# A change to a kernel

A Trainium2 kernel in raw Bass. Each change is traced through the code before it is run; then its result is given, and at the end why.

## The inputs

The reference program's inputs, by name, type and shape:

~~~text
x: float32 [4, 512, 512]
ctx_512: float32 [4, 512, 128]
L0_xattn_W_k: float32 [128, 128]
L0_xattn_b_k: float32 [128]
L0_xattn_ln_gamma: float32 [512]
L0_xattn_ln_beta: float32 [512]
L0_ffn_Wg: float32 [8, 512]
L0_ffn_W1: float32 [8, 352, 512]
L0_ffn_W2: float32 [8, 352, 512]
L0_ffn_W3: float32 [8, 512, 352]
~~~

## The kernel

This version passes the check below. Parts that the changes do not touch are left out, as marked.

~~~python
from contextlib import ExitStack
import numpy as np
import concourse.bass as bass
from concourse import mybir
ALU = mybir.AluOpType
ACT = mybir.ActivationFunctionType
F32, F16, BF16, I32, U32 = mybir.dt.float32, mybir.dt.float16, mybir.dt.bfloat16, mybir.dt.int32, mybir.dt.uint32
AX = mybir.AxisListType
P = 128
B, N, D = 4, 512, 512
C = 128
E, H = 8, 352
T = B * N
TPB = N // P
G = T // P
DC = D // P
HCH = [(0, 128), (128, 128), (256, 96)]
HC = len(HCH)
TOPK = 2
NT = (TOPK * T + E * (P - 1)) // P
NQ = NT + 1
ROW = D + 4
XEPS, SEPS = 1e-5, 1e-6
# ... lines 24 to 30 stand in the diff
def wait(eng, sem, value):
# ... lines 32 to 38 stand in the diff
            return ctx.enter_context(nc.sbuf_tensor(name, shape, dt))
        def sem(name):
# ... lines 41 to 53 stand in the diff
        gam_s = sb("gam_s", [P, N])
        beta_s = sb("beta_s", [P, N])
        x_s = sb("x_s", [P, TPB, D])
        kv_s = sb("kv_s", [P, N])
# ... lines 58 to 64 left out
        n_s = sb("n_s", [P, 2, D])
# ... lines 66 to 70 left out
        iota = sb("iota", [P, P])
# ... lines 72 to 74 left out
        half = sb("half", [P, 1])
        inv_d = sb("inv_d", [P, 1])
        eps_x = sb("eps_x", [P, 1])
        spare_v = sb("spare_v", [1, 16])
# ... lines 79 to 93 stand in the diff
        msq = sb("msq", [P, TPB])
        bn = sb("bn", [P, 2, 6])
# ... lines 96 to 132 left out
        scol = sb("scol", [P, 2], U32)
        ecol = sb("ecol", [P, NQ])
# ... lines 135 to 148 stand in the diff
        wmul = sb("wmul", [P, 2])
        s_const = sem("s_const")
        s_key = sem("s_key")
        s_gam = sem("s_gam")
        s_cin = sem("s_cin")
# ... lines 154 to 165 stand in the diff
        s_zr = sem("s_zr")
        s_ngam = sem("s_ngam")
        s_kvp, s_kv, s_kneg, s_kvc, s_kvjp, s_kvj = [sem(n) for n in ("s_kvp", "s_kv", "s_kneg", "s_kvc", "s_kvjp", "s_kvj")]
        s_Gp, s_G, s_op, s_o, s_ogp, s_prod, s_mp, s_msq, s_kvg = [
            sem(n) for n in ("s_Gp", "s_G", "s_op", "s_o", "s_ogp", "s_prod", "s_mp", "s_msq", "s_kvg")]
        s_dl, s_ed, s_wd, s_w1, s_w2, s_wi = [sem(n) for n in ("s_dl", "s_ed", "s_wd", "s_w1", "s_w2", "s_wi")]
        s_bn, s_mv, s_va, s_al, s_S, s_T, s_L, s_E, s_ei, s_x1 = [
            sem(n) for n in ("s_bn", "s_mv", "s_va", "s_al", "s_S", "s_T", "s_L", "s_E", "s_ei", "s_x1")]
        s_xn, s_sq, s_vd, s_vr, s_rs, s_n, s_nTp, s_nT, s_scp, s_sc, s_top, s_ti = [
            sem(n) for n in ("s_xn", "s_sq", "s_vd", "s_vr", "s_rs", "s_n", "s_nTp", "s_nT", "s_scp", "s_sc", "s_top", "s_ti")]
        s_r = sem("s_r")
        s_oh, s_cntp, s_ohq, s_rq, s_ohr, s_tab, s_et = [
# ... lines 178 to 185 stand in the diff
            for s, v in waits:
                wait(eng, s, v)
            if all(isinstance(v, int) for _, v in waits):
                return
            if eng is nc.vector or eng.engine == nc.vector.engine:
                eng.memset(spare_v[:, site:site + 1], 0.0)
            else:
                eng.tensor_tensor(spare_p[0:1, site:site + 1], half[0:1, :], half[0:1, :], ALU.add)
        def lag(b, i, k):
            while k > i:
                b, i = b - 1, i + TPB
            return b, i - k
# ... lines 198 to 219 stand in the diff
        def expert_tiles(eng, body):
            for t in range(FIRST):
                body(t // 2, t % 2)
# ... lines 223 to 227 left out
        def second(j, r):
            return isinstance(j, int) and (j, r) == (0, 1)
        def exists(t):
            return not isinstance(t, int) or 0 <= t < NT
        block = ctx.enter_context(nc.Block())
        @block.sync
        def _(eng):
# ... lines 235 to 239 left out
            eng.dma_start(xT_s, xT[0]).then_inc(s_xT, 16)
            for dst, src in ((gam_s[:, :], gamma.to_broadcast([P, N])), (beta_s[:, :], beta.to_broadcast([P, N]))):
                eng.dma_start(dst, src).then_inc(s_gam, 16)
            for i in range(TPB):
# ... lines 244 to 270 stand in the diff
                if real(b1):
                    g = g_of(b1, i1)
                    eng.wait_ge(s_x1, g + 1)
                    eng.dma_start(orows[bass.ds(g, 1)].rearrange("a p d -> (a p) d"), x1_s[:, i1 % 2, :]).then_inc(s_stx[i1 % 2], 16)
                    if real(b1 + 1):
                        eng.dma_start(x_s[:, i1, :], xrows[bass.ds(g + TPB, 1)].rearrange("a p d -> (a p) d")).then_inc(s_xl[i1], 16)
# ... lines 277 to 293 stand in the diff
            eng.memset(ident[:, :], 0.0).then_inc(s_const, 1)
            eng.memset(below[:, :], 1.0).then_inc(s_const, 1)
            eng.memset(ones[:, :], 1.0).then_inc(s_const, 1)
            eng.memset(half[:, :], -0.5).then_inc(s_const, 1)
            eng.memset(inv_d[:, :], 1.0 / D).then_inc(s_const, 1)
            eng.memset(eps_x[:, :], XEPS).then_inc(s_const, 1)
            eng.memset(guard[:, :], 1e-30).then_inc(s_const, 1)
# ... lines 301 to 310 left out
            def scale(b, i):
# ... lines 312 to 315 left out
            def norm(b, i):
                g, k = g_of(b, i), i % 2
                eng.wait_ge(s_sq, g + 1)
                eng.tensor_tensor(vd[:, k:k + 1], ssq[:, k:k + 1], inv_d[:, :], ALU.mult).then_inc(s_vd, 1)
                eng.wait_ge(s_vd, g + 1)
                eng.tensor_tensor(vr[:, k:k + 1], vd[:, k:k + 1], eps_x[:, :], ALU.add).then_inc(s_vr, 1)
                eng.wait_ge(s_vr, g + 1)
                wait(eng, s_n, g - 1)
                eng.tensor_tensor(rstd[:, k:k + 1], vr[:, k:k + 1], half[:, :], ALU.pow).then_inc(s_rs, 1)
                hold(eng, 0, (s_rs, g + 1), (s_stn[k], 16 * (b * TPB // 2 + i // 2)), (s_nTp, g - 1))
# ... lines 326 to 349 stand in the diff
            eng.wait_ge(s_const, NCONST)
            eng.tensor_tensor(oh_q.rearrange("p (g k) q -> p g (k q)", k=TOPK), oh_q.rearrange("p (g k) q -> p g (k q)", k=TOPK),
                              tok1[:, :, None].to_broadcast([P, G, TOPK * NQ]), ALU.mult).then_inc(s_rq, 1)
# ... lines 353 to 369 left out
            def body(j, r):
                gather(j + 1, r)
                t = 2 * j + r - 1
                if exists(t):
                    eng.tensor_copy(scol[:, 1 - r:2 - r], sidx[:, bass.ds(t, 1)]).then_inc(s_scc, 1)
                    hold(eng, 2, (s_scc, t + 1), (s_y, t + 1), (s_sct, 16 * t))
                    eng.indirect_dma_start(out=out, out_offset=bass.IndirectOffsetOnAxis(ap=scol[:, 1 - r:2 - r], axis=0),
# ... lines 377 to 382 stand in the diff
        def _(eng):
            eng.wait_ge(s_const, 4)
            eng.activation(spare_a[:, 0:1], half[:, :], ACT.Exp)
# ... lines 386 to 405 left out
            def slot(b, i):
# ... lines 407 to 412 left out
                if real(b):
# ... lines 414 to 416 left out
                    eng.activation(L_s[:, k, :], L_s[:, k, :], ACT.Exp, scale=-1.0, bias=lmin[:, k:k + 1],
                                   accum_out=esum[:, k:k + 1]).then_inc(s_E, 1)
# ... lines 419 to 422 left out
                if real(b1):
# ... lines 424 to 427 left out
                    eng.activation(junk[:, :], x1_s[:, k, :], ACT.Square, bias=xneg[:, k:k + 1],
                                   accum_out=ssq[:, k:k + 1]).then_inc(s_sq, 1)
# ... lines 430 to 434 left out
                    kvj_evac(b + 1)
                if real(b3) and i3 == 3:
# ... lines 437 to 454 stand in the diff
                if exists(t):
# ... lines 456 to 505 stand in the diff
            def centre_keys(b):
                eng.wait_ge(s_kv, b + 1)
                eng.tensor_scalar(kneg[:, :], ksum[:, :], -1.0 / N, None, ALU.mult).then_inc(s_kneg, 1)
                eng.wait_ge(s_kneg, b + 1)
                eng.tensor_scalar(kv_s[:, :], kv_s[:, :], kneg[:, 0:1], None, ALU.add).then_inc(s_kvc, 1)
# ... lines 511 to 534 left out
            def router(b):
                cols = bass.ds(b * TPB, TPB)
# ... lines 537 to 540 left out
            def router_weights(b):
                cols = bass.ds(b * TPB, TPB)
                eng.wait_ge(s_ed, b + 1)
                eng.tensor_scalar(wden[:, cols], edl[:, cols], 1.0, None, ALU.add).then_inc(s_wd, 1)
                eng.wait_ge(s_wd, b + 1)
                w1 = wrow[:, cols, 0:1].rearrange("p g a -> p (g a)")
                w2 = wrow[:, cols, 1:2].rearrange("p g a -> p (g a)")
# ... lines 548 to 577 stand in the diff
                bn_, in_ = lead(b, i)
                if real(bn_):
# ... lines 580 to 588 left out
                if real(b1):
# ... lines 590 to 596 left out
                    eng.scalar_tensor_tensor(x1_s[:, k, :], L_s[:, k, :], einv[:, k:k + 1], x_s[:, i1, :], ALU.mult, ALU.add,
                                             accum_out=xsum[:, k:k + 1]).then_inc(s_x1, 1)
                    eng.wait_ge(s_x1, g + 1)
                    eng.tensor_scalar(xneg[:, k:k + 1], xsum[:, k:k + 1], -1.0 / D, None, ALU.mult).then_inc(s_xn, 1)
                if i == TPB - 1 and real(bn_):
                    mean_square(bn_)
# ... lines 603 to 609 stand in the diff
                if real(b3):
                    g = g_of(b3, i3)
                    eng.wait_ge(s_scp, g + 3)
                    eng.wait_ge(s_ti, g + 1)
                    eng.tensor_copy(sc[:, :], bank[7][:, 0:E]).then_inc(s_sc, 1)
                    hold(eng, 5, (s_sc, g + 2))
                    eng.max(top[:, i3, :], sc[:, :]).then_inc(s_top, 1)
                    hold(eng, 6, (s_top, g + 1))
# ... lines 618 to 627 stand in the diff
            eng.memset(spare_v[:, 15:16], 0.0).then_inc(s_ti, 1)
            centre_keys(0)
            eng.wait_ge(s_gam, 16 * 2)
# ... lines 631 to 637 stand in the diff
                ins.then_inc(s_r, 1)
                eng.wait_ge(s_r, steps[0])
            eng.wait_ge(s_const, NCONST)
            eng.wait_ge(s_wi, B)
            eng.wait_ge(s_op, B)
            eng.tensor_tensor(oh[:, :, :, :], wrow[:, :, 2:4, None].to_broadcast([P, G, TOPK, E]),
                              iota[:, None, None, 0:E].to_broadcast([P, G, TOPK, E]), ALU.is_equal).then_inc(s_oh, 1)
# ... lines 645 to 668 left out
            for h in range(2):
                cols = slice(h * G * TOPK // 2, (h + 1) * G * TOPK // 2)
                eng.tensor_tensor(oh_r[:, cols, :], rf[:, cols, None].to_broadcast([P, G * TOPK // 2, P]),
                                  iota[:, None, :].to_broadcast([P, G * TOPK // 2, P]), ALU.is_equal).then_inc(s_ohr, 1)
            then(eng.tensor_tensor(cmp_t, iota[:, 0:NQ, None].to_broadcast([P, NQ, E]),
                                   tend[:, None, :].to_broadcast([P, NQ, E]), ALU.is_ge))
            then(eng.tensor_reduce(ecol[:, :], cmp_t, AX.X, ALU.add))
            then(eng.tensor_scalar(ecol[:, :], ecol[:, :], float(E - 1), None, ALU.min))
# ... lines 677 to 702 stand in the diff
                    return
                eng.wait_ge(s_mT, t + 1)
                eng.scalar_tensor_tensor(nTm[r][:, D:2 * D], bank[5][:, :], NSCALE, nTm[r][:, 0:D], ALU.mult,
# ... lines 706 to 734 stand in the diff
            def warm(moving, times):
                for _ in range(times):
                    eng.matmul(bank[7][:, 0:moving.shape[-1]], ones16[:, :], moving, start=True, stop=True)
            def keys(b):
                wait(eng, s_prod, b)
                eng.matmul(bank[0][:, :], wk_s[:, :], ctx_s[:, bass.ds(b * N, N)], start=True, stop=True).then_inc(s_kvp, 1)
            def turn_keys(b):
                eng.wait_ge(s_kvc, b + 1)
                wait(eng, s_msq, b)
                for c in range(TPB):
                    mm = eng.transpose(bank[1][:, c * C:(c + 1) * C], kv_s[:, c * P:(c + 1) * P], ident[:, :])
                mm.then_inc(s_kvjp, 1)
            def gram(b):
                eng.wait_ge(s_kvj, b + 1)
                eng.wait_ge(s_kv, b + 1)
                for c in range(TPB):
                    mm = eng.matmul(bank[0][:, 0:C], kvj_s[:, c, :], kvj_s[:, c, :], start=(c == 0), stop=(c == TPB - 1))
                mm.then_inc(s_Gp, 1)
            def outs(b):
                eng.wait_ge(s_xT, 16 * (b + 1))
                eng.wait_ge(s_kvj, b + 1)
                for c in range(DC):
                    mm = eng.matmul(bank[1][:, :], kvj_s[:, c, :], xT_s[:, c * N:(c + 1) * N], start=(c == 0), stop=(c == DC - 1))
# ... lines 758 to 762 left out
            def squares(b):
                eng.wait_ge(s_prod, b + 1)
                for i in range(TPB):
                    mm = eng.matmul(bank[1][:, i:i + 1], prod_s[:, i * P:(i + 1) * P], ones[:, 0:1], start=True, stop=True)
                mm.then_inc(s_mp, 1)
# ... lines 768 to 773 left out
            def turn_n(b, i):
                if real(b):
                    g, k = g_of(b, i), i % 2
                    eng.wait_ge(s_n, g + 1)
                    wait(eng, s_nT, g)
# ... lines 779 to 802 stand in the diff
                    eng.wait_ge(s_nT, g + 1)
                    eng.wait_ge(s_sc, g + 1)
                    for c in range(DC):
                        mm = eng.matmul(bank[7][:, 0:E], nT_s[:, i3 % 2, c * P:(c + 1) * P], wg_s[:, c, :], start=(c == 0), stop=(c == DC - 1))
                    mm.then_inc(s_scp, 1)
# ... lines 808 to 826 left out
            outs(0)
# ... lines 828 to 834 stand in the diff
                for k in range(TOPK):
# ... lines 836 to 841 left out
            for c in range(G * TOPK):
                if c % G == 0:
                    eng.wait_ge(s_ohr, c // G + 1)
                mm = eng.matmul(bank[2][:, 0:NQ], oh_r[:, c, :], oh_q[:, c, :], start=(c == 0), stop=(c == G * TOPK - 1))
            mm.then_inc(s_tab, 1)
            warm(oh[:, :, :, :].rearrange("p g k e -> p (g k e)"), WARM_GATHER)
            def turn_rows(j, r):
# ... lines 849 to 851 left out
                eng.wait_ge(s_ng[r], 16 * (j + 1))
                wait(eng, s_mT, t)
                wait(eng, s_ml, t)
# ... lines 855 to 866 stand in the diff
                return mm
# ... lines 868 to 899 stand in the diff
    from concourse.bass_utils import run_bass_kernel_spmd
    def chunks(a):
        return np.ascontiguousarray(a.reshape(-1, P, a.shape[-1]).transpose(1, 0, 2))
    x = np.asarray(x)
    w1, w2, w3 = np.asarray(L0_ffn_W1), np.asarray(L0_ffn_W2), np.asarray(L0_ffn_W3)
    w12 = np.stack([w1.transpose(0, 2, 1), w2.transpose(0, 2, 1)], axis=2)
    w3t = w3.transpose(0, 2, 1)
    arrays = {
# ... lines 908 to 910 left out
        "wkT": np.ascontiguousarray(np.asarray(L0_xattn_W_k).T),
        "bk": np.asarray(L0_xattn_b_k).reshape(P, 1),
        "gamma": np.asarray(L0_xattn_ln_gamma).reshape(1, N),
# ... lines 914 to 921 stand in the diff
    out = nc.dram_tensor("out_0", [T + P, D], F32, kind="ExternalOutput").ap()
    build(nc, *aps, out)
    r = run_bass_kernel_spmd(nc, [{f"in_{k}": v for k, v in arrays.items()}], core_ids=[0])
    return r.results[0]["out_0"][:T].reshape(B, N, D)
~~~

## The check

Each version is built for the chip and then run in the instruction-level simulator with its race detector on. The run must end, and the outputs must be finite and agree with the reference within bounds. A version can fail by a data race, a semaphore race, a deadlock, NaN or inf, wrong values, a read of memory that it has not written, or a refusal by the build. The simulator fills memory that was never written with NaN and refuses most reads of bytes that still belong to an earlier tile. The race detector takes semaphore waits and drains, with what follows from them, as order. Queue order serves between TensorE's matmuls and transposes, except in the row-tile case below; on another engine it does not order a compute instruction's write after an earlier compute instruction's read, whatever the distance. It also counts as data races, when nothing orders them, two engines on one PSUM bank and 32-partition quadrant, reads included; two matmuls from different row tiles of one tiling mode into one bank and quadrant; and two Pool instructions in which different Q7 cores both read or both write the same 16 partitions, the cores being counted from each operand's start partition. A wait on an engine's compute instruction covers its earlier compute instructions. Most reads of SBUF or PSUM bytes last written under another tensor's name are refused, padding included.

## Change 1, to the kernel above

~~~diff
--- before.py
+++ after.py
@@ -24,7 +24,7 @@
 NTHR = T // P
 W12N, W3N = DC * 2 * H, HC * D
 WH = W12N // 2
-AHEAD, AHEAD_LOW = 3, 1
+RING = 4
 WARM_GATHER = 28
 NSCALE = 2.0 ** 10
 WSCALE = 2.0 ** 15
@@ -32,7 +32,7 @@
     if isinstance(value, int) and value <= 0:
         return
     eng.wait_ge(sem, value)
-def build(nc, x, xT, ctxT, wkT, bk, gamma, beta, wgT, w12, w3a, w3b, out):
+def build(nc, x, xT, ctxT, wkT, bk, gamma, beta, wgT, w12, w3, out):
     ctx = ExitStack()
     with ctx:
         def sb(name, shape, dt=F32):
@@ -41,13 +41,14 @@
             return ctx.enter_context(nc.semaphore(name))
         bank = [ctx.enter_context(nc.psum_tensor(f"bank{i}", [P, 512], F32)) for i in range(8)]
         n_table = nc.dram_tensor("n_table", [T, ROW], F32, kind="Internal").ap()
-        W12 = sb("W12", [P, E * W12N])
+        Wp = sb("Wp", [P, E * 2 * W12N], F16)
+        W3 = sb("W3", [P, E * W3N])
+        wst = [W3[:, k * W12N:(k + 1) * W12N] for k in range(RING)]
         stage = sb("stage", [P, 2 * W12N])
-        parts = [[stage[:, r * W12N:(r + 1) * W12N].bitcast(F16)[:, k * W12N:(k + 1) * W12N] for k in range(2)] for r in range(2)]
-        W3 = sb("W3", [P, E * W3N])
+        w3p = [stage[:, o:o + W3N].bitcast(F16) for o in (2 * W12N - W3N, DC * N)]
         xT_s = stage[:, 0:DC * N]
         ctx_s = stage[:, DC * N:DC * N + T]
-        wjunk_a, wjunk_v = [stage[:, DC * N + T + k * WH // 2:DC * N + T + (k + 1) * WH // 2].bitcast(BF16) for k in range(2)]
+        wjunk = stage[:, DC * N + T:DC * N + T + WH // 2].bitcast(BF16)
         wk_s = sb("wk_s", [P, C])
         bk_s = sb("bk_s", [P, 1])
         wg_s = sb("wg_s", [P, DC, E])
@@ -79,15 +80,20 @@
         spare_a = sb("spare_a", [P, 2])
         spare_p = sb("spare_p", [1, 16])
         ones = sb("ones", [P, P])
-        guard = sb("guard", [P, 2])
-        wsq = sb("wsq", [P, 4])
+        guard = sb("guard", [P, E])
+        wsq = sb("wsq", [P, 2, 2])
         wsum = sb("wsum", [P, 2])
         wrs = sb("wrs", [P, 2])
+        wrec = sb("wrec", [P, 2])
         wscale = sb("wscale", [P, E])
-        wscalet = sb("wscalet", [P, NQ])
-        wrec = sb("wrec", [P, 2])
         winv = sb("winv", [P, E])
-        invt = sb("invt", [P, NQ])
+        winvh = sb("winvh", [P, E])
+        w3sq = sb("w3sq", [P, E])
+        w3sum = sb("w3sum", [P, E])
+        w3rs = sb("w3rs", [P, E])
+        w3sc = sb("w3sc", [P, E])
+        w3rec = sb("w3rec", [P, E])
+        yinv = sb("yinv", [P, E])
         zero8 = sb("zero8", [P, E])
         ksum = sb("ksum", [P, 1])
         kneg = sb("kneg", [P, 1])
@@ -135,14 +141,15 @@
         ecoli = sb("ecoli", [P, NQ], I32)
         oh_r = xT_s[:, 0:G * TOPK * P // 2].bitcast(F16).rearrange("p (c r) -> p c r", r=P)
         oh_q = ctx_s[:, 0:G * TOPK * NQ // 2].bitcast(F16).rearrange("p (c q) -> p c q", q=NQ)
-        cmp_t, cmp_u = [ctx_s[:, 1024 + k * NQ * E:1024 + (k + 1) * NQ * E].rearrange("p (t e) -> p t e", e=E) for k in range(2)]
+        cmp_t = beta_s[:, 0:NQ * E].rearrange("p (t e) -> p t e", e=E)
         zrow = prod_s
+        w3junk = stage[:, 2 * W12N - W3N:2 * W12N - W3N // 2].bitcast(BF16)
         x_flat = x_s[:, :, :].rearrange("p a n -> p (a n)")
         ng = [x_flat[:, k * ROW:(k + 1) * ROW] for k in range(2)]
         nTm = [v[:, :].bitcast(F16) for v in (kvg_s, kv_s)]
         act_a = [L_s[:, k, 0:H] for k in range(2)]
         hid = [x1_s[:, k, 0:H] for k in range(2)]
-        hT = [n_s[:, k, 0:HC * P].rearrange("p (c m) -> p c m", m=P) for k in range(2)]
+        hT = [n_s[:, k, 0:HC * P].bitcast(F16).rearrange("p (k c m) -> p k (c m)", k=2, m=P) for k in range(2)]
         ym = [oT_s[:, :], kvj_s[:, :, :].rearrange("p a n -> p (a n)")]
         wm = sb("wm", [P, 2])
         wsel = sb("wsel", [P, 2])
@@ -154,12 +161,14 @@
         s_zst = sem("s_zst")
         s_xT = sem("s_xT")
         s_xl = [sem(f"s_xl{i}") for i in range(TPB)]
-        s_we, s_wo = sem("s_we"), sem("s_wo")
-        s_w3 = sem("s_w3")
-        s_wqa, s_wqv, s_wqp, s_wsum, s_wrs, s_wsc, s_winv = [
-            sem(n) for n in ("s_wqa", "s_wqv", "s_wqp", "s_wsum", "s_wrs", "s_wsc", "s_winv")]
-        s_wx = sem("s_wx")
+        s_w = [sem(f"s_wl{i}") for i in range(RING)]
+        s_w3 = [sem(f"s_w3_{i}") for i in range(E)]
+        s_wq, s_wqp, s_wsum, s_wmax, s_wrs, s_wsc, s_wrec, s_winv = [
+            sem(n) for n in ("s_wq", "s_wqp", "s_wsum", "s_wmax", "s_wrs", "s_wsc", "s_wrec", "s_winv")]
         s_hi, s_lo = sem("s_hi"), sem("s_lo")
+        s_w3q, s_w3qp, s_w3s, s_w3r, s_w3sc, s_w3rec, s_yinv, s_yt = [
+            sem(n) for n in ("s_w3q", "s_w3qp", "s_w3s", "s_w3r", "s_w3sc", "s_w3rec", "s_yinv", "s_yt")]
+        s_w3h, s_w3l = sem("s_w3h"), sem("s_w3l")
         s_stx = [sem(f"s_stx{i}") for i in range(2)]
         s_stn = [sem(f"s_stn{i}") for i in range(2)]
         s_wst = sem("s_wst")
@@ -178,8 +187,8 @@
             sem(n) for n in ("s_oh", "s_cntp", "s_ohq", "s_rq", "s_ohr", "s_tab", "s_et")]
         s_idx = sem("s_idx")
         s_ng = [sem(f"s_ng{i}") for i in range(2)]
-        s_mTp, s_mT, s_ml, s_ap, s_a, s_bp, s_h, s_hTp, s_hT, s_yp, s_y, s_ws, s_wm = [
-            sem(n) for n in ("s_mTp", "s_mT", "s_ml", "s_ap", "s_a", "s_bp", "s_h", "s_hTp", "s_hT", "s_yp", "s_y", "s_ws", "s_wm")]
+        s_mTp, s_mT, s_ml, s_ap, s_a, s_bp, s_h, s_hTp, s_hT, s_hl, s_yp, s_y, s_ws, s_wm = [
+            sem(n) for n in ("s_mTp", "s_mT", "s_ml", "s_ap", "s_a", "s_bp", "s_h", "s_hTp", "s_hT", "s_hl", "s_yp", "s_y", "s_ws", "s_wm")]
         s_sct, s_gc, s_scc = sem("s_sct"), sem("s_gc"), sem("s_scc")
         NCONST = 15
         def hold(eng, site, *waits):
@@ -198,22 +207,17 @@
         def lead(b, i, k=1):
             return (b, i + k) if i + k < TPB else (b + 1, i + k - TPB)
         def real(b):
-            return not isinstance(b, int) or 0 <= b < B
+            return 0 <= b < B
         def body_slots(b):
             return [(b - 1, TPB - 1)] + [(b, i) for i in range(TPB - 1)]
-        def batches(eng, slot, after=None, weights=None):
-            def body(b):
+        def batches(slot, after=None, weights=None):
+            for b in range(B + 1):
                 for q, (b_, i) in enumerate(body_slots(b)):
                     slot(b_, i)
                     if weights:
-                        weights(b, q)
+                        weights(TPB * b + q)
                 if after:
                     after(b)
-            body(0)
-            with eng.Fori(1, B - 1) as b:
-                body(b)
-            body(B - 1)
-            body(B)
         def g_of(b, i):
             return b * TPB + i
         FIRST, PAIRS = 3, (NT - 2 - 3) // 2
@@ -244,27 +248,30 @@
                 eng.dma_start(x_s[:, i, :], xrows[i]).then_inc(s_xl[i], 16)
             for dst, src in ((wg_s[:, :, :], wgT), (ctx_s[:, N:T], ctxT[:, N:T])):
                 eng.dma_start(dst, src).then_inc(s_cin, 16)
-            w3v = W3[:, :].rearrange("p (c d) -> p c d", d=D)
-            def load_w12(e, s_w, before):
-                wait(eng, s_w, 16 * before)
-                eng.dma_start(W12[:, bass.ds(e * W12N, W12N)], w12[bass.ds(e, 1)].rearrange("a p n -> (a p) n")).then_inc(s_w, 16)
+            def load_w12(e):
+                wait(eng, s_lo, 2 * (e - RING) + 2)
+                eng.dma_start(wst[e % RING], w12[e]).then_inc(s_w[e % RING], 16)
             def load_w3(e):
-                wait(eng, s_w3, 32 * e)
-                one = bass.ds(e, 1)
-                eng.dma_start(w3v[:, bass.ds(e * HC, 2), :], w3a[one].rearrange("a p c d -> (a p) c d")).then_inc(s_w3, 16)
-                eng.dma_start(w3v[0:HCH[2][1], bass.ds(e * HC + 2, 1), :].rearrange("p c d -> p (c d)"),
-                              w3b[one].rearrange("a p d -> (a p) d")).then_inc(s_w3, 16)
-            def weights(b, q):
-                if q == 1 and real(b + 1):
-                    load_w12(2 * b + 2, s_we, b + 1)
-                if q == 2 and real(b):
-                    load_w3(b)
-                if q == 3 and real(b + 1):
-                    load_w12(2 * b + 3, s_wo, b + 1)
-            load_w12(0, s_we, 0)
-            load_w12(1, s_wo, 0)
+                first = min(E - 1, RING + (e * W3N + W3N - 1) // W12N)
+                eng.wait_ge(s_lo, 2 * first + 2)
+                eng.dma_start(W3[:, e * W3N:(e + 1) * W3N], w3[e]).then_inc(s_w3[e], 16)
+            def weights(n):
+                if n in (0, 2):
+                    load_w12(2 + n // 2)
+                if n % 2 == 1 and RING <= (n + 3) // 2 < E:
+                    load_w12((n + 3) // 2)
+                if n == 13:
+                    load_w3(0)
+                if n == 15:
+                    load_w3(1)
+                    load_w3(2)
+                if n == 17:
+                    load_w3(3)
+                    load_w3(4)
+            load_w12(0)
+            load_w12(1)
             def slot(b, i):
-                if i == TPB - 1 and real(b + 2) and not (isinstance(b, int) and b < -1):
+                if i == TPB - 1 and real(b + 2) and b >= -1:
                     eng.wait_ge(s_op, b + 2)
                     eng.dma_start(xT_s, xT[bass.ds(b + 2, 1)].rearrange("a p n -> p (a n)")).then_inc(s_xT, 16)
                 b1, i1 = lag(b, i, 1)
@@ -277,17 +284,17 @@
                     eng.wait_ge(s_n, g + 1)
                     eng.dma_start(nrows[bass.ds(g, 1), :, 0:D].rearrange("a p d -> (a p) d"), n_s[:, i1 % 2, :]).then_inc(s_stn[i1 % 2], 16)
             def router_store(b):
-                if isinstance(b, int) and b == 0:
+                if b == 0:
                     return
                 eng.wait_ge(s_w2, b)
                 eng.wait_ge(s_wi, b)
                 eng.dma_start(nrows[bass.ds((b - 1) * TPB, TPB), :, D:ROW].rearrange("g p k -> p g k"),
                               wrow[:, bass.ds((b - 1) * TPB, TPB), :]).then_inc(s_wst, 16)
-            batches(eng, slot, router_store, weights)
+            batches(slot, router_store, weights)
+            for e in range(5, E):
+                load_w3(e)
             eng.wait_ge(s_zr, 1)
             eng.dma_start(out[T:T + P, :], zrow[:, :]).then_inc(s_zst, 16)
-            for e in range(B, E):
-                load_w3(e)
             eng.wait_ge(s_sct, 16 * NT)
         @block.gpsimd
         def _(eng):
@@ -326,24 +333,26 @@
                 eng.tensor_scalar(n_s[:, k, :], x1_s[:, k, :], xneg[:, k:k + 1], rstd[:, k:k + 1], ALU.add, ALU.mult).then_inc(s_n, 1)
             def gamma_keys(b):
                 eng.wait_ge(s_kvc, b + 1)
-                wait(eng, s_ngam, 2 if isinstance(b, int) else 0)
+                wait(eng, s_ngam, 2)
                 wait(eng, s_S, TPB * b)
                 eng.tensor_tensor(kvg_s[:, :], kv_s[:, :], gam_s[:, :], ALU.mult).then_inc(s_kvg, 1)
             def slot(b, i):
                 bn_, in_ = lead(b, i)
                 if real(bn_):
                     scale(bn_, in_)
-                if i == 2 and real(b):
-                    eng.wait_ge(s_wsum, 2 * b + 2)
-                    wait(eng, s_winv, 2 * b)
-                    eng.tensor_tensor(wrs[:, :], wsum[:, :], half[:, 0:1].to_broadcast([P, 2]), ALU.pow).then_inc(s_wrs, 1)
+                n = TPB * (b + 1) + i - (TPB - 1)
+                if n % 2 == 1 and 0 <= (n - 1) // 2 < E:
+                    k = (n - 1) // 2
+                    eng.wait_ge(s_wmax, k + 1)
+                    wait(eng, s_winv, 2 * (k - 1))
+                    eng.tensor_tensor(wrs[:, k % 2:k % 2 + 1], wsum[:, k % 2:k % 2 + 1], half[:, :], ALU.pow).then_inc(s_wrs, 1)
                 b1, i1 = lag(b, i, 1)
                 if real(b1):
                     norm(b1, i1)
                 if i == 1 and real(b + 1):
                     gamma_keys(b + 1)
             gamma_keys(0)
-            batches(eng, slot)
+            batches(slot)
             eng.wait_ge(s_mp, B)
             eng.memset(zrow[:, :], 0.0).then_inc(s_zr, 1)
             eng.wait_ge(s_ohq, 1)
@@ -377,6 +386,8 @@
                                            in_=ym[1 - r], in_offset=None, compute_op=ALU.add).then_inc(s_sct, 16)
             gather(0, 0)
             gather(0, 1)
+            eng.wait_ge(s_w3s, 1)
+            eng.tensor_tensor(w3rs[:, :], w3sum[:, :], half[:, 0:1].to_broadcast([P, E]), ALU.pow).then_inc(s_w3r, 1)
             eng.wait_ge(s_idx, 2)
             expert_tiles(eng, body)
         @block.scalar
@@ -437,18 +448,31 @@
                     eng.wait_ge(s_dl, b3 + 1)
                     cols = bass.ds(b3 * TPB, TPB)
                     eng.activation(edl[:, cols], dlt[:, cols], ACT.Exp).then_inc(s_ed, 1)
-            def weights(b, q):
-                if q < 2 and real(b):
-                    eng.wait_ge(s_we, 16 * (b + 1))
-                    wait(eng, s_wqp, b)
-                    wait(eng, s_wqa, 2 * b + q)
-                    eng.activation(wjunk_a, W12[:, bass.ds(2 * b * W12N + q * WH, WH)], ACT.Square,
-                                   accum_out=wsq[:, q:q + 1]).then_inc(s_wqa, 1)
+            def squares(k, h):
+                eng.wait_ge(s_w[k % RING], 16 * (k // RING + 1))
+                wait(eng, s_wqp, k - 1)
+                wait(eng, s_wq, 2 * k + h)
+                eng.activation(wjunk, wst[k % RING][:, h * WH:(h + 1) * WH], ACT.Square,
+                               accum_out=wsq[:, k % 2, h:h + 1]).then_inc(s_wq, 1)
+            def weights(n):
+                if n // 2 + 1 < E:
+                    squares(n // 2 + 1, n % 2)
+                k, h = n // 2 - 1, n % 2
+                if 0 <= k < E:
+                    eng.wait_ge(s_wsc, k + 1)
+                    eng.activation(Wp[:, 2 * k * W12N + h * WH:2 * k * W12N + (h + 1) * WH], wst[k % RING][:, h * WH:(h + 1) * WH],
+                                   ACT.Copy, scale=wscale[:, k:k + 1]).then_inc(s_hi, 1)
             eng.wait_ge(s_key, 16 * 3)
             kv_evac(0)
             kvj_evac(0)
             o_evac(0)
-            batches(eng, slot, None, weights)
+            squares(0, 0)
+            squares(0, 1)
+            batches(slot, None, weights)
+            for e in range(E):
+                eng.wait_ge(s_w3[e], 16)
+                wait(eng, s_w3q, e)
+                eng.activation(w3junk, W3[:, e * W3N:(e + 1) * W3N], ACT.Square, accum_out=w3sq[:, e:e + 1]).then_inc(s_w3q, 1)
             eng.activation(spare_a[:, 1:2], half[:, :], ACT.Silu)
             def mT_evac(j, r):
                 t = 2 * j + r
@@ -456,50 +480,41 @@
                     eng.wait_ge(s_mTp, t + 1)
                     wait(eng, s_bp, t - 1)
                     eng.activation(nTm[r][:, 0:D], bank[5][:, :], ACT.Copy, scale=NSCALE).then_inc(s_mT, 1)
-            def high_parts(j, r, chunks):
-                t = 2 * j + r
+            def w3_high(t, r, e, c):
                 if not exists(t):
                     return
-                e = eng.value_load(ecoli[0:1, bass.ds(t, 1)], min_val=0, max_val=E - 1)
-                wait(eng, s_bp, t - 1)
-                for c in chunks:
-                    eng.activation(parts[r][0][:, c * 2 * H:(c + 1) * 2 * H], W12[:, bass.ds(e * W12N + c * 2 * H, 2 * H)], ACT.Copy,
-                                   scale=wscalet[:, bass.ds(t, 1)]).then_inc(s_hi, 1)
+                wait(eng, s_yp, t - 1)
+                eng.activation(w3p[r][:, c * D:(c + 1) * D], W3[:, bass.ds(e * W3N + c * D, D)], ACT.Copy,
+                               scale=w3sc[:, bass.ds(e, 1)]).then_inc(s_w3h, 1)
             def tile(j, r):
                 t = 2 * j + r
                 j1, r1 = j + (1 if r else 0), 1 - r
+                e = None
                 if exists(t):
+                    e = eng.value_load(ecoli[0:1, bass.ds(t, 1)], min_val=0, max_val=E - 1)
                     eng.wait_ge(s_ap, t + 1)
                     wait(eng, s_h, t - 1)
-                    eng.activation(act_a[r], bank[r][:, 0:H], ACT.Silu, scale=invt[:, bass.ds(t, 1)]).then_inc(s_a, 1)
+                    eng.activation(act_a[r], bank[r][:, 0:H], ACT.Silu, scale=winv[:, bass.ds(e, 1)]).then_inc(s_a, 1)
                 if exists(t - 1):
                     eng.wait_ge(s_hTp, t)
                     wait(eng, s_yp, t - 2)
-                    for c, (_, n) in enumerate(HCH):
-                        if c == 0:
-                            eng.activation(hT[1 - r][:, 0:2, :].rearrange("p c m -> p (c m)"), bank[6][:, 0:2 * P], ACT.Copy).then_inc(s_hT, 1)
-                        if c == 2:
-                            eng.activation(hT[1 - r][0:n, 2, :], bank[6][0:n, 2 * P:3 * P], ACT.Copy).then_inc(s_hT, 1)
-                high_parts(j1, r1, range(AHEAD, DC))
+                    eng.activation(hT[1 - r][:, 0, :], bank[6][:, 0:HC * P], ACT.Copy).then_inc(s_hT, 1)
+                w3_high(t, r, e, 0)
+                w3_high(t, r, e, 1)
                 if not second(j1, r1):
                     mT_evac(j1, r1)
-                high_parts(j + 1, r, range(AHEAD))
+                w3_high(t, r, e, 2)
                 if exists(t - 1):
                     eng.wait_ge(s_yp, t)
                     eng.wait_ge(s_wm, t)
                     wait(eng, s_sct, 16 * (t - 2))
                     eng.activation(ym[1 - r], bank[4 if r else 7][:, :], ACT.Copy, scale=wm[:, 1 - r:2 - r]).then_inc(s_y, 1)
-            eng.wait_ge(s_wx, 1)
             eng.wait_ge(s_et, 1)
             eng.wait_ge(s_tab, 1)
-            eng.wait_ge(s_we, 16 * E // 2)
-            eng.wait_ge(s_wo, 16 * E // 2)
-            high_parts(0, 0, range(DC))
+            eng.wait_ge(s_winv, 2 * E)
             mT_evac(0, 0)
-            eng.wait_ge(s_wx, 2)
-            high_parts(0, 1, range(AHEAD - 1))
             mT_evac(0, 1)
-            high_parts(0, 1, range(AHEAD - 1, AHEAD))
+            eng.wait_ge(s_w3sc, 1)
             expert_tiles(eng, tile)
         @block.vector
         def _(eng):
@@ -548,30 +563,32 @@
                 eng.reciprocal(w1, wden[:, cols]).then_inc(s_w1, 1)
                 eng.wait_ge(s_w1, b + 1)
                 eng.tensor_tensor(w2, edl[:, cols], w1, ALU.mult).then_inc(s_w2, 1)
-            def weight_sums(b):
-                eng.wait_ge(s_wqp, b + 1)
-                wait(eng, s_wrs, b)
-                eng.tensor_reduce(wsum[:, :], bank[7][:, E:E + 4].rearrange("p (k h) -> p k h", h=2), AX.X, ALU.add).then_inc(s_wsum, 1)
-                eng.wait_ge(s_wsum, 2 * b + 1)
-                eng.tensor_tensor(wsum[:, :], wsum[:, :], guard[:, :], ALU.max).then_inc(s_wsum, 1)
-            def weight_scale(b):
-                eng.wait_ge(s_wrs, b + 1)
-                eng.tensor_scalar(wscale[:, bass.ds(2 * b, 2)], wrs[:, :], WSCALE, None, ALU.mult).then_inc(s_wsc, 1)
-                eng.reciprocal(wrec[:, :], wrs[:, :]).then_inc(s_winv, 1)
-                eng.wait_ge(s_winv, 2 * b + 1)
-                eng.tensor_scalar(winv[:, bass.ds(2 * b, 2)], wrec[:, :], 1.0 / (WSCALE * NSCALE), None, ALU.mult).then_inc(s_winv, 1)
-            def weights(b, q):
-                if q < 2 and real(b):
-                    eng.wait_ge(s_wo, 16 * (b + 1))
-                    wait(eng, s_wqp, b)
-                    first = isinstance(b, int) and b == 0
-                    for h in ([[], [0, 1]][q] if first else [q]):
-                        half_w = W12[:, bass.ds((2 * b + 1) * W12N + h * WH, WH)]
-                        wait(eng, s_wqv, 2 * b + h)
-                        eng.scalar_tensor_tensor(wjunk_v, half_w, 1.0, half_w, ALU.mult, ALU.mult,
-                                                 accum_out=wsq[:, 2 + h:3 + h]).then_inc(s_wqv, 1)
-                if q == 3 and real(b):
-                    weight_scale(b)
+            def weight_sums(k):
+                eng.wait_ge(s_wqp, k + 1)
+                wait(eng, s_wrs, k - 1)
+                cols = slice(k % 2, k % 2 + 1)
+                eng.tensor_reduce(wsum[:, cols], bank[7][:, E:E + 2], AX.X, ALU.add).then_inc(s_wsum, 1)
+                eng.wait_ge(s_wsum, k + 1)
+                eng.tensor_tensor(wsum[:, cols], wsum[:, cols], guard[:, 0:1], ALU.max).then_inc(s_wmax, 1)
+            def weight_scale(k):
+                eng.wait_ge(s_wrs, k + 1)
+                r = wrs[:, k % 2:k % 2 + 1]
+                eng.tensor_scalar(wscale[:, k:k + 1], r, WSCALE, None, ALU.mult).then_inc(s_wsc, 1)
+                eng.tensor_scalar(winvh[:, k:k + 1], r, 2.0 ** 7 / (WSCALE * NSCALE), None, ALU.mult).then_inc(s_winv, 1)
+                eng.reciprocal(wrec[:, k % 2:k % 2 + 1], r).then_inc(s_wrec, 1)
+                eng.wait_ge(s_wrec, k + 1)
+                eng.tensor_scalar(winv[:, k:k + 1], wrec[:, k % 2:k % 2 + 1], 1.0 / (WSCALE * NSCALE), None, ALU.mult).then_inc(s_winv, 1)
+            def weights(n):
+                if n % 2 == 1 and 0 <= (n - 1) // 2 < E:
+                    weight_scale((n - 1) // 2)
+                k, h = (n - 3) // 2, (n - 3) % 2
+                if 0 <= k < E:
+                    eng.wait_ge(s_hi, 2 * k + h + 1)
+                    cols = slice(h * WH, (h + 1) * WH)
+                    high = Wp[:, 2 * k * W12N:(2 * k + 1) * W12N]
+                    low = Wp[:, (2 * k + 1) * W12N:(2 * k + 2) * W12N]
+                    eng.scalar_tensor_tensor(low[:, cols], wst[k % RING][:, cols], wscale[:, k:k + 1], high[:, cols],
+                                             ALU.mult, ALU.subtract).then_inc(s_lo, 1)
             def slot(b, i):
                 if i == 3 and real(b + 1):
                     square_in(b + 1)
@@ -603,7 +620,8 @@
                     scale_in(bn_, in_)
                 if i == 2 and real(b + 1):
                     gram_copy(b + 1)
-                weights(*((b + 1, 0) if i == TPB - 1 else (b, i + 1)))
+                n = TPB * (b + 1) + i - (TPB - 1)
+                weights(n)
                 if i == 3 and real(b + 2):
                     centre_keys(b + 2)
                 b3, i3 = lag(b, i, 3)
@@ -618,10 +636,10 @@
                     eng.max_index(topi[:, i3, :], top[:, i3, :], sc[:, :]).then_inc(s_ti, 1)
                     if i3 == 3:
                         router(b3)
-                        if not isinstance(b, int) or b < B:
+                        if b < B:
                             router_weights(b3)
-                if i == 1 and real(b):
-                    weight_sums(b)
+                if n % 2 == 0 and 0 <= n // 2 < E:
+                    weight_sums(n // 2)
             eng.memset(spare_v[:, 12:13], 0.0).then_inc(s_scp, 1)
             eng.memset(spare_v[:, 13:14], 0.0).then_inc(s_scp, 1)
             eng.memset(spare_v[:, 14:15], 0.0).then_inc(s_sc, 1)
@@ -631,7 +649,7 @@
             eng.tensor_scalar(gam_s[:, :], gam_s[:, :], -1.0, None, ALU.mult).then_inc(s_ngam, 1)
             eng.tensor_scalar(beta_s[:, :], beta_s[:, :], -1.0, None, ALU.mult).then_inc(s_ngam, 1)
             gram_copy(0)
-            batches(eng, slot)
+            batches(slot)
             steps = [0]
             def then(ins):
                 steps[0] += 1
@@ -677,26 +695,25 @@
             eng.tensor_copy(ecoli[:, :], ecol[:, :]).then_inc(s_et, 1)
             eng.wait_ge(s_tab, 1)
             eng.tensor_scalar(gidx[:, :], bank[2][:, 0:NQ], -1.0, 0.0, ALU.add, ALU.max).then_inc(s_idx, 1)
-            eng.wait_ge(s_wsc, B)
-            eng.wait_ge(s_winv, 2 * B)
-            then(eng.tensor_tensor(cmp_t, ecol[:, :, None].to_broadcast([P, NQ, E]),
-                                   iota[:, None, 0:E].to_broadcast([P, NQ, E]), ALU.is_equal))
-            then(eng.tensor_tensor(cmp_u, cmp_t, wscale[:, None, :].to_broadcast([P, NQ, E]), ALU.mult))
-            eng.tensor_reduce(wscalet[:, :], cmp_u, AX.X, ALU.add).then_inc(s_wx, 1)
-            then(eng.tensor_tensor(cmp_t, cmp_t, winv[:, None, :].to_broadcast([P, NQ, E]), ALU.mult))
-            eng.tensor_reduce(invt[:, :], cmp_t, AX.X, ALU.add).then_inc(s_wx, 1)
             then(eng.tensor_scalar(tfree[:, 0:NQ], bank[2][:, 0:NQ], 0.0, dump1[:, 0:1], ALU.is_equal, ALU.mult))
             eng.scalar_tensor_tensor(sidx[:, :], bank[2][:, 0:NQ], -1.0, tfree[:, 0:NQ], ALU.add, ALU.add).then_inc(s_idx, 1)
-            def low_parts(j, r, chunks):
-                t = 2 * j + r
+            def w3_scale():
+                eng.wait_ge(s_w3qp, 1)
+                eng.tensor_tensor(w3sum[:, :], bank[4][:, 0:E], guard[:, :], ALU.max).then_inc(s_w3s, 1)
+                eng.wait_ge(s_w3r, 1)
+                eng.tensor_scalar(w3sc[:, :], w3rs[:, :], WSCALE, None, ALU.mult).then_inc(s_w3sc, 1)
+                eng.reciprocal(w3rec[:, :], w3rs[:, :]).then_inc(s_w3rec, 1)
+                eng.wait_ge(s_winv, 2 * E)
+                eng.scalar_tensor_tensor(yinv[:, :], winv[:, :], 2.0 ** 28, winv[:, :], ALU.mult, ALU.mult).then_inc(s_yt, 1)
+                eng.wait_ge(s_yt, 1)
+                eng.wait_ge(s_w3rec, 1)
+                eng.tensor_tensor(yinv[:, :], yinv[:, :], w3rec[:, :], ALU.mult).then_inc(s_yinv, 1)
+            def w3_low(t, r, e, c):
                 if not exists(t):
                     return
-                e = eng.value_load(ecoli[0:1, bass.ds(t, 1)], min_val=0, max_val=E - 1)
-                for c in chunks:
-                    cols = slice(c * 2 * H, (c + 1) * 2 * H)
-                    eng.wait_ge(s_hi, DC * t + c + 1)
-                    eng.scalar_tensor_tensor(parts[r][1][:, cols], W12[:, bass.ds(e * W12N + c * 2 * H, 2 * H)],
-                                             wscalet[:, bass.ds(t, 1)], parts[r][0][:, cols], ALU.mult, ALU.subtract).then_inc(s_lo, 1)
+                eng.wait_ge(s_w3h, HC * t + c + 1)
+                eng.scalar_tensor_tensor(w3p[r][:, W3N + c * D:W3N + (c + 1) * D], W3[:, bass.ds(e * W3N + c * D, D)],
+                                         w3sc[:, bass.ds(e, 1)], w3p[r][:, c * D:(c + 1) * D], ALU.mult, ALU.subtract).then_inc(s_w3l, 1)
             def low_rows(j, r):
                 t = 2 * j + r
                 if not exists(t):
@@ -706,29 +723,34 @@
                                          ALU.subtract).then_inc(s_ml, 1)
             def tile(j, r):
                 t = 2 * j + r
-                if not exists(t):
-                    return
-                eng.wait_ge(s_ng[r], 16 * (j + 1))
-                wait(eng, s_wm, t)
-                eng.tensor_scalar(wsel[:, :], ng[r][:, D + 2:D + 4], ecol[:, bass.ds(t, 1)], None, ALU.is_equal).then_inc(s_ws, 1)
-                hold(eng, 7, (s_ws, t + 1), (s_y, t - 1))
-                eng.tensor_tensor_reduce(wmul[:, :], wsel[:, :], ng[r][:, D:D + 2], 1.0, 0.0, ALU.mult, ALU.add,
-                                         wm[:, r:r + 1]).then_inc(s_wm, 1)
-                low_parts(j + (1 if r else 0), 1 - r, range(AHEAD_LOW, DC))
-                eng.wait_ge(s_a, t + 1)
-                eng.wait_ge(s_bp, t + 1)
-                wait(eng, s_hTp, t - 1)
-                eng.scalar_tensor_tensor(hid[r], bank[2 + r][:, 0:H], invt[:, bass.ds(t, 1)], act_a[r], ALU.mult, ALU.mult).then_inc(s_h, 1)
-                if not second(j + (1 if r else 0), 1 - r):
-                    low_rows(j + (1 if r else 0), 1 - r)
-                low_parts(j + 1, r, range(AHEAD_LOW))
-            eng.wait_ge(s_wx, 2)
+                e = None
+                if exists(t):
+                    e = eng.value_load(ecoli[0:1, bass.ds(t, 1)], min_val=0, max_val=E - 1)
+                    eng.wait_ge(s_ng[r], 16 * (j + 1))
+                    wait(eng, s_wm, t)
+                    eng.tensor_scalar(wsel[:, :], ng[r][:, D + 2:D + 4], ecol[:, bass.ds(t, 1)], yinv[:, bass.ds(e, 1)],
+                                      ALU.is_equal, ALU.mult).then_inc(s_ws, 1)
+                    hold(eng, 7, (s_ws, t + 1), (s_y, t - 1))
+                    eng.tensor_tensor_reduce(wmul[:, :], wsel[:, :], ng[r][:, D:D + 2], 1.0, 0.0, ALU.mult, ALU.add,
+                                             wm[:, r:r + 1]).then_inc(s_wm, 1)
+                if exists(t - 1):
+                    eng.wait_ge(s_hT, t)
+                    eng.tensor_tensor(hT[1 - r][:, 1, :], bank[6][:, 0:HC * P], hT[1 - r][:, 0, :], ALU.subtract).then_inc(s_hl, 1)
+                w3_low(t, r, e, 0)
+                if exists(t):
+                    eng.wait_ge(s_a, t + 1)
+                    eng.wait_ge(s_bp, t + 1)
+                    wait(eng, s_hTp, t - 1)
+                    eng.scalar_tensor_tensor(hid[r], bank[2 + r][:, 0:H], winvh[:, bass.ds(e, 1)], act_a[r], ALU.mult, ALU.mult).then_inc(s_h, 1)
+                    if not second(j + (1 if r else 0), 1 - r):
+                        low_rows(j + (1 if r else 0), 1 - r)
+                w3_low(t, r, e, 1)
+                w3_low(t, r, e, 2)
             eng.wait_ge(s_et, 1)
-            low_parts(0, 0, range(DC - 1))
             low_rows(0, 0)
-            low_parts(0, 0, range(DC - 1, DC))
-            low_parts(0, 1, range(AHEAD_LOW))
             low_rows(0, 1)
+            w3_scale()
+            eng.wait_ge(s_yinv, 1)
             expert_tiles(eng, tile)
         @block.tensor
         def _(eng):
@@ -779,24 +801,23 @@
                     for c in range(DC):
                         mm = eng.transpose(bank[6][:, c * P:(c + 1) * P], n_s[:, k, c * P:(c + 1) * P], ident[:, :])
                     mm.then_inc(s_nTp, 1)
-            def weight_norms(b):
-                if not isinstance(b, int) or b > 0:
-                    eng.wait_ge(s_sc, g_of(*lag(b, 1, 3)) + 1)
-                eng.wait_ge(s_wqa, 2 * b + 2)
-                eng.wait_ge(s_wqv, 2 * b + 2)
-                eng.matmul(bank[7][:, E:E + 4], ones[:, :], wsq[:, :], start=True, stop=True).then_inc(s_wqp, 1)
+            def weight_norms(k, n):
+                wait(eng, s_sc, n - 3 if n > 4 else 0)
+                eng.wait_ge(s_wq, 2 * k + 2)
+                eng.matmul(bank[7][:, E:E + 2], ones[:, :], wsq[:, k % 2, :], start=True, stop=True).then_inc(s_wqp, 1)
             def slot(b, i):
-                draining = isinstance(b, int) and b >= B
+                draining = b >= B
+                n = TPB * (b + 1) + i - (TPB - 1)
                 if draining:
                     turn_n(*lag(b, i, 2))
                 if i == 3 and real(b + 1):
                     squares(b + 1)
                 if i == 1 and real(b + 1):
                     gram(b + 1)
-                if i == 1 and real(b):
-                    weight_norms(b)
-                if i == 2 and real(b):
-                    eng.wait_ge(s_wsum, 2 * b + 1)
+                if n % 2 == 0 and 0 <= n // 2 < E:
+                    weight_norms(n // 2, n)
+                if n % 2 == 1 and 0 <= n // 2 < E:
+                    eng.wait_ge(s_wsum, n // 2 + 1)
                 b3, i3 = lag(b, i, 3)
                 if real(b3):
                     g = g_of(b3, i3)
@@ -828,7 +849,7 @@
             gram_outs(0)
             sims(0, 0)
             eng.wait_ge(s_cin, 16 * 2)
-            batches(eng, slot)
+            batches(slot)
             eng.wait_ge(s_oh, 1)
             eng.matmul(bank[0][:, 0:G * E], below[:, :], oh[:, :, 0, :], start=True, stop=False)
             for s in range(1, G):
@@ -855,12 +876,10 @@
                 for c in range(DC):
                     mm = eng.transpose(bank[5][:, c * P:(c + 1) * P], ng[r][:, c * P:(c + 1) * P], ident[:, :])
                 mm.then_inc(s_mTp, 1)
-            def up(t, which, r):
+            def up(e, which, r):
                 for c in range(DC):
                     n_high, n_low = [nTm[r][:, k * D + c * P:k * D + (c + 1) * P] for k in range(2)]
-                    w_high, w_low = [parts[r][k][:, (2 * c + which) * H:(2 * c + which + 1) * H] for k in range(2)]
-                    if which == 0:
-                        eng.wait_ge(s_lo, DC * t + c + 1)
+                    w_high, w_low = [Wp[:, bass.ds(e * (2 * W12N) + (k * W12N + (2 * c + which) * H), H)] for k in range(2)]
                     for k, (n_, w_) in enumerate(((n_high, w_high), (n_high, w_low), (n_low, w_high))):
                         mm = eng.matmul(bank[2 * which + r][:, 0:H], n_, w_, start=(c == 0 and k == 0),
                                         stop=(c == DC - 1 and k == 2))
@@ -868,32 +887,38 @@
             def tile(j, r):
                 t = 2 * j + r
                 if exists(t):
+                    e = eng.value_load(ecoli[0:1, bass.ds(t, 1)], min_val=0, max_val=E - 1)
                     eng.wait_ge(s_ml, t + 1)
                     wait(eng, s_a, t - 1)
-                    up(t, 0, r).then_inc(s_ap, 1)
+                    up(e, 0, r).then_inc(s_ap, 1)
                 if exists(t - 1):
                     eng.wait_ge(s_h, t)
-                    wait(eng, s_hT, 2 * (t - 1))
+                    wait(eng, s_hl, t - 1)
                     for c, (h0, n) in enumerate(HCH):
                         mm = eng.transpose(bank[6][0:n, c * P:(c + 1) * P], hid[1 - r][:, h0:h0 + n], ident[:, :])
                     mm.then_inc(s_hTp, 1)
                 if exists(t):
                     wait(eng, s_h, t - 1)
-                    up(t, 1, r).then_inc(s_bp, 1)
+                    up(e, 1, r).then_inc(s_bp, 1)
                 if not second(j + (1 if r else 0), 1 - r):
                     turn_rows(j + (1 if r else 0), 1 - r)
                 if exists(t - 1):
-                    e = eng.value_load(ecoli[0:1, bass.ds(t - 1, 1)], min_val=0, max_val=E - 1)
-                    eng.wait_ge(s_w3, 32 * e + 32)
-                    eng.wait_ge(s_hT, 2 * t)
+                    eng.wait_ge(s_w3l, HC * t)
+                    eng.wait_ge(s_hl, t)
                     wait(eng, s_y, t - 2)
                     for c, (h0, n) in enumerate(HCH):
-                        mm = eng.matmul(bank[4 if r else 7][:, :], hT[1 - r][0:n, c, :],
-                                        W3[0:n, bass.ds(e * W3N + c * D, D)], start=(c == 0), stop=(c == HC - 1))
+                        h_high, h_low = [hT[1 - r][0:n, k, c * P:(c + 1) * P] for k in range(2)]
+                        w_high, w_low = [w3p[1 - r][0:n, k * W3N + c * D:k * W3N + (c + 1) * D] for k in range(2)]
+                        for k, (h_, w_) in enumerate(((h_high, w_high), (h_low, w_high), (h_high, w_low))):
+                            mm = eng.matmul(bank[4 if r else 7][:, :], h_, w_, start=(c == 0 and k == 0),
+                                            stop=(c == HC - 1 and k == 2))
                     mm.then_inc(s_yp, 1)
             eng.wait_ge(s_et, 1)
+            eng.wait_ge(s_lo, 2 * E)
             turn_rows(0, 0)
             turn_rows(0, 1)
+            eng.wait_ge(s_w3q, E)
+            eng.matmul(bank[4][:, 0:E], ones[:, :], w3sq[:, :], start=True, stop=True).then_inc(s_w3qp, 1)
             expert_tiles(eng, tile)
 def kernel(x, ctx_512, L0_xattn_W_k, L0_xattn_b_k, L0_xattn_ln_gamma, L0_xattn_ln_beta, L0_ffn_Wg, L0_ffn_W1, L0_ffn_W2, L0_ffn_W3):
     import concourse.bacc as bacc
@@ -914,8 +939,7 @@
         "beta": np.asarray(L0_xattn_ln_beta).reshape(1, N),
         "wgT": chunks(np.asarray(L0_ffn_Wg).T),
         "w12": np.stack([chunks(w12[e].reshape(D, 2 * H)).reshape(P, DC * 2 * H) for e in range(E)]),
-        "w3a": np.stack([chunks(w3t[e][:2 * P]) for e in range(E)]),
-        "w3b": np.ascontiguousarray(w3t[:, 2 * P:]),
+        "w3": np.stack([chunks(np.concatenate([w3t[e], np.zeros((HC * P - H, D), w3t.dtype)])).reshape(P, W3N) for e in range(E)]),
     }
     nc = bacc.Bacc("TRN2", target_bir_lowering=False, num_devices=1)
     aps = [nc.dram_tensor(f"in_{k}", v.shape, F32, kind="ExternalInput").ap() for k, v in arrays.items()]
~~~

### Trace

1. The diff, in order.
- Constants: RING=4 replaces AHEAD.
- SBUF: W12 becomes Wp in F16; W3 doubles as the `wst` ring; `w3p`, `wjunk` and `w3junk` lie in `stage`; `cmp_t` moves to `beta_s`; small scale tensors and an F16 `hT` pair are added.
- Semaphores: s_w[4], s_w3[8], s_wq, s_wmax, s_wrec, s_w3*, s_yt, s_yinv and s_hl.
- `batches` is unrolled.
- Sync: new load schedule.
- Pool: one `pow` per expert, plus one for W3.
- ACT: squares, high halves, W3 squares, W3 high parts.
- Vector: sums, scales, low halves, W3 low parts, hidden low part.
- TensorE: norms in bank 7 and bank 4, three-term products.
- Host: padded w3.

2. Space. W12N=2816 and W3N=1536. W12 took 8·2816·4=90112 bytes; Wp takes 8·2·2816·2=90112. W3 and stage keep their sizes. The small tensors trade 320 bytes of `wscalet`/`invt` for about as much. No net growth of note.

3. Stage overlap. xT_s is columns 0-2047, ctx_s 2048-4095, wjunk 4096-4799, w3junk 4096-4863, w3p[0] 4096-5631, w3p[1] 2048-3583. Does w3p[1] overwrite oh_q (2048-2687) too early? ACT executes `eng.wait_ge(s_tab, 1)` before any `w3_high`, and the table matmuls precede that increment. Vector's low part waits for s_w3h. Closed. `cmp_t` needs 40·8=320 of beta_s's 512 columns and is written before its reduce. Unprinted aliases of beta_s cannot be judged.

4. Slot numbering. `body_slots` with n=4b+q gives n=0..19; n = TPB*(b+1)+i-3 gives the same number for slot (b,i): (-1,3) is 0, (0,0) is 1, (4,2) is 19. They agree.

5. Ring reuse. Experts 0..3 need no wait. `load_w12(4)` at n=5 waits s_lo≥2; Vector makes lo of k=0 at n=3 and 4. Expert 7 at n=11 waits 8, made at n=9 and 10. s_lo follows s_hi, so ACT's reads are covered as well. s_w[0] goes to 32 only after the wait for 16 has passed on ACT. No semaphore race.

6. W3 loads over the ring. e=0 covers 0-1535, slot 0, last expert 4: wait 10. e=1 ends at 3071, slot 1: wait 12. e=4 ends at 7679, slot 2: wait 14. e=5 ends at 9215, slot 3: wait 16. e=7 is clamped to 16. At n=13, 15 and 17 the required lows come from Vector n≤12, 14 and 16, so Sync never waits for a later slot. Every byte is protected.

7. Norm chain. ACT's squares(k,1) is at n=2k-1, TensorE's norm at 2k, Vector's sum at the end of slot 2k, Pool's pow and Vector's scale at 2k+1, ACT's high at 2k+2 and 2k+3, Vector's low at 2k+3 and 2k+4. For k=7 that ends at 18, below 19. wsq[k%2] is protected by s_wqp≥k-1; wsum by s_wrs≥k-1; wrs by s_winv≥2(k-1). Is the rewrite of wrec[k%2] ordered after Vector's own read at k-2? Vector waits s_wrs≥k+1, and the Pool instruction behind it waited for that winv. Ordered.

8. Bank 7. Can the norm matmul meet a Vector read? The last scores before slot n are g=n-5; their copy brings s_sc, with its one seed, to n-3: exactly the wait. At n=4 no score exists yet. The norm's reader is covered at odd n by `eng.wait_ge(s_wsum, n // 2 + 1)` before the next scores. In slot n the scores follow the norm with start=True; the Trainium skill's PSUM page says this clears bits, not data, so E:E+2 survives.

9. Can that s_wsum wait deadlock? Vector's slot (b,3) runs `centre_keys(b + 2)` before weight_sums. In later batches TensorE's next scores already wait for the sc copy behind `centre_keys`, so keys are issued earlier there. The keys call lines are left out; nothing printed shows a cycle at n=0.

10. Is guard written before Vector reads it at n=0? Vector has no printed s_const wait there. s_wqp comes from TensorE after sims(0,0). `gamma_keys` waits on s_S before rewriting kvg_s, which points to sims reading kvg_s; Pool made that after its memsets. That line is left out, but the chain is consistent.

11. W3 startup. ACT squares all eight after s_w3[e]; the pad rows are host zeros, so all 128 partitions are written. TensorE puts the sums in bank 4 after s_w3q≥8; Vector reads after s_w3qp; Pool's pow stands behind the first two gathers, which TensorE's row turns need. Vector runs both `low_rows` before `w3_scale`; ACT runs both `mT_evac` before s_w3sc. No cycle. The first y into bank 4 waits s_w3l, after Vector's read.

12. Tiles 0, 1 and t. At t=0: up0, s_ap, silu, w3_high 0 and 1, w3_low 0, hid after s_bp, w3_low 1 and 2. At t=1 TensorE transposes after s_h≥1, ACT evacuates bank 6, Vector subtracts after s_hT≥1, and y waits s_w3l≥3 and s_hl≥1. At t the hT high write waits s_yp≥t-2, which frees tile t-3's buffer; w3_high waits s_yp≥t-1, which frees tile t-2's. Bank 6 is rewritten after s_hl≥t-1, hence after both readers. At t=39 `exists` is false: e=None is unused, while Vector still makes the last low part.

13. ACT reads bank6[:,0:384], but the third transpose writes only 96 partitions. Are partitions 96-127 of columns 256-383 unwritten? `turn_n` filled all 128 partitions of 512 columns during the batches. They hold finite stale values, and the matmul takes 0:n only. Not a fault.

14. Scaling. With r=1/norm, bank 2 holds 2^25·r times the value; winvh=r·2^-18 gives 2^7·r². W3 adds 2^15·r3. yinv = 2^-50·r^-2·2^28/r3 = 2^-22/(r²·r3). The product is exact. r² relative to 360k weights keeps the hidden value near 0.2, and W3 scaled by 2^15/norm is tens: F16 high and low both hold it. Two pointer scalars of `tensor_scalar` share F32.

15. Operands. Vector's subtract takes one PSUM and one SBUF input; Pool touches no PSUM; the F16 operands pair; host array order matches `build`. Each is legal.

16. Weighing. The riskiest new access is the norm matmul in bank 7 beside the score copies, closed by `wait(eng, s_sc, n - 3 if n > 4 else 0)` and the s_wsum wait. Next is the W3 load over the ring, closed by its s_lo wait. Residual doubt lies in left-out aliases and slot lines. The forecast is a pass.

Verdict before the run: it passes the check (chance of passing: 80 in 100).

### Result

The version passed the check. It also gave the right result on a Trainium2 chip.

## Why change 1 passed

A near version deadlocked:

~~~text
DeadlockException: Deadlock detected!
simulate(): machine quiescent with 20 timeline(s) still parked — deadlock:
  Core 0: DVE waits for PE, PE waits for DVE.
  The program has branches, so an instruction said to be still to come may never run.
  Core 0: DVE is stuck at I-2087 (TensorTensor, kernel.py:701): s_w3qp (Sem133) is 0 and must be >= 1. PE I-3044 (Matmult, kernel.py:921) would add 1, but comes 4 instructions after I-3039, where PE is stuck.
  Core 0: PE is stuck at I-3039 (Matmult, kernel.py:877): s_ml (Sem205) is 0 and must be >= 1. DVE I-2090 (TensorScalarPtr, kernel.py:722) would
~~~

From that version to this one:

~~~diff
--- before.py
+++ after.py
@@ -698,7 +698,7 @@
             then(eng.tensor_scalar(tfree[:, 0:NQ], bank[2][:, 0:NQ], 0.0, dump1[:, 0:1], ALU.is_equal, ALU.mult))
             eng.scalar_tensor_tensor(sidx[:, :], bank[2][:, 0:NQ], -1.0, tfree[:, 0:NQ], ALU.add, ALU.add).then_inc(s_idx, 1)
-            eng.wait_ge(s_w3qp, 1)
-            eng.tensor_tensor(w3sum[:, :], bank[4][:, 0:E], guard[:, :], ALU.max).then_inc(s_w3s, 1)
             def w3_scale():
+                eng.wait_ge(s_w3qp, 1)
+                eng.tensor_tensor(w3sum[:, :], bank[4][:, 0:E], guard[:, :], ALU.max).then_inc(s_w3s, 1)
                 eng.wait_ge(s_w3r, 1)
                 eng.tensor_scalar(w3sc[:, :], w3rs[:, :], WSCALE, None, ALU.mult).then_inc(s_w3sc, 1)
~~~

The easiest place to break is the start of the expert phase, where Vector and TensorE each need the other's result. TensorE runs `turn_rows(0, 0)`, `turn_rows(0, 1)`, then the matmul of `w3sq` that increments s_w3qp. For t=1, `wait(eng, s_ml, t)` asks for s_ml ≥ 1, which only Vector's `low_rows(0, 0)` supplies. So Vector must not wait on s_w3qp before that call.

The near version placed `eng.wait_ge(s_w3qp, 1)` directly after the `sidx` instruction, ahead of both `low_rows` calls. Its message shows the pair: DVE at I-2087 needs s_w3qp, whose matmul I-3044 stands behind I-3039; PE at I-3039 needs s_ml. I-2090, whose line is cut off, is likely `low_rows(0, 0)`.

This version moves the wait into `w3_scale()`, called after `low_rows(0, 0)` and `low_rows(0, 1)`. The rest of the loop is open too. ACT runs both `mT_evac` calls before `eng.wait_ge(s_w3sc, 1)`. Pool issues both gathers before `eng.wait_ge(s_w3s, 1)`, and Vector has already issued both s_idx increments.

The deciding rule comes from the code and the message: each engine stops at its first unmet wait, so an increment placed behind it never comes if meeting that wait depends on it. The result on the chip was also right.

The trace in hindsight. The forecast was right. Step 11 decided it: "Vector runs both `low_rows` before `w3_scale`" is the order whose reversal deadlocked in the near version, though the step did not spell out the s_ml ≥ 1 wait of `turn_rows(0, 1)`. Recounted: lows at n=11 and 12 meet the wait of 10 for W3 expert 0, scores before slot n end at g=n-5, and yinv is 2^-22/(r²·r3). Step 9 on the keys calls, step 10 on `guard` and step 3 on other uses of `beta_s` rested on left-out lines; the pass settles them for the simulator. Step 14's hidden value "near 0.2" guessed the weights' size; the right outputs leave no visible overflow or loss there.

To carry over. When a one-off reduction through TensorE is inserted into a pipeline's start-up, list for each engine the waits that stand before its increment, and check that the consumer has already issued every increment those earlier instructions need.
